# Re-scheduling of a hand-synchronised conditioned-FFN kernel: conditioning-matrix build, bias seeding of the PSUM accumulators, weight-quantisation interleave and the output tail

A Trainium2 kernel in raw Bass, reviewed for correctness before it was run.

## The reference

~~~python
import numpy as np
import jax
import jax.numpy as jnp
def _softmax(x, axis=-1):
    return jax.nn.softmax(x, axis=axis)
def _gelu(x):
    return jax.nn.gelu(x, approximate=True)
def _silu(x):
    return jax.nn.silu(x)
def _sigmoid(x):
    return jax.nn.sigmoid(x)
def _layernorm(x, axis=-1, eps=1e-05):
    m = jnp.mean(x, axis=axis, keepdims=True)
    v = jnp.var(x, axis=axis, keepdims=True)
    return (x - m) / jnp.sqrt(v + eps)
def _scatter_add(tgt, idx, src, axis=0):
    return tgt.at[idx].add(src)
def _segment_sum(src, seg, n):
    return jax.ops.segment_sum(src, seg, n)
kernel_name = 'mk_adaln_ffn_d1_seqx_r8_cbd707'
def setup_inputs(seed: int=0):
    np.random.seed(seed)
    _w = jnp.asarray
    def _rec_inputs():
        import jax
        import jax.numpy as jnp
        _rk = jax.random.key(seed)
        x = -0.000125 + 0.9999 * jax.random.normal(jax.random.fold_in(_rk, 1), (32, 32, 256), jnp.float32)
        _lenS = 32 - jax.random.randint(jax.random.fold_in(_rk, 7), (32,), 0, max(1, 32 // 4) + 1, jnp.int32)
        _lenS2 = 32 - jax.random.randint(jax.random.fold_in(_rk, 8), (32,), 0, max(1, 32 // 4) + 1, jnp.int32)
        itok_B_0_7 = jax.random.randint(jax.random.fold_in(_rk, 11), (32,), 0, 8, jnp.int32)
        fside_8xS_0 = -0.00162727 + 0.0609077 * jax.random.normal(jax.random.fold_in(_rk, 12), (8, 32), jnp.float32)
        return (x, itok_B_0_7, fside_8xS_0)
    x, itok_B_0_7, fside_8xS_0 = _rec_inputs()
    def _L0_cond_setup():
        import jax, jax.numpy as jnp
        import numpy as np
        B, C, T = (64, 32, 256)
        D, N = (32, 8)
        key = jax.random.key(seed)
        k_x, k_s, k_w, k_b = jax.random.split(key, 4)
        scale = 1.0 / np.sqrt(C)
        x = jax.random.normal(k_x, (B, C, T), dtype=jnp.float32)
        subjects = jax.random.randint(k_s, (B,), 0, N, dtype=jnp.int64)
        weights = jax.random.normal(k_w, (N, C, D), dtype=jnp.float32) * scale
        bias = jax.random.normal(k_b, (N, D), dtype=jnp.float32) * scale
        return {'x': x, 'subjects': subjects, 'weights': weights, 'bias': bias}
    _L0_cond_all = _L0_cond_setup()
    _L0_cond_in = {k: v for k, v in _L0_cond_all.items() if k in ('weights',)}
    del _L0_cond_all
    def _L0_ffn_setup():
        import jax, jax.numpy as jnp
        import numpy as np
        B, S, H, I = (1, 64, 256, 768)
        def _quantized_matmul(x, w, scale):
            wq = w.astype(jnp.float8_e4m3fn).astype(x.dtype)
            y = jnp.einsum('bsi,io->bso', x, wq)
            return y * scale
        key = jax.random.key(seed)
        ks = jax.random.split(key, 7)
        return {'x': jax.random.normal(ks[0], (B, S, H), dtype=jnp.float32), 'gate_w': jax.random.normal(ks[1], (H, I), dtype=jnp.float32) * 0.02, 'up_w': jax.random.normal(ks[2], (H, I), dtype=jnp.float32) * 0.02, 'down_w': jax.random.normal(ks[3], (I, H), dtype=jnp.float32) * 0.02, 'gate_scale': jax.random.uniform(ks[4], (I,), dtype=jnp.float32, minval=0.5, maxval=1.5), 'up_scale': jax.random.uniform(ks[5], (I,), dtype=jnp.float32, minval=0.5, maxval=1.5), 'down_scale': jax.random.uniform(ks[6], (H,), dtype=jnp.float32, minval=0.5, maxval=1.5)}
    _L0_ffn_all = _L0_ffn_setup()
    _L0_ffn_in = {k: v for k, v in _L0_ffn_all.items() if k in ('gate_w', 'up_w', 'down_w', 'gate_scale', 'up_scale', 'down_scale')}
    del _L0_ffn_all
    return {'x': x, 'itok_B_0_7': itok_B_0_7, 'fside_8xS_0': fside_8xS_0, 'L0_cond_weights': _L0_cond_in['weights'], 'L0_ffn_gate_w': _L0_ffn_in['gate_w'], 'L0_ffn_up_w': _L0_ffn_in['up_w'], 'L0_ffn_down_w': _L0_ffn_in['down_w'], 'L0_ffn_gate_scale': _L0_ffn_in['gate_scale'], 'L0_ffn_up_scale': _L0_ffn_in['up_scale'], 'L0_ffn_down_scale': _L0_ffn_in['down_scale']}
def reference(x, itok_B_0_7, fside_8xS_0, L0_cond_weights, L0_ffn_gate_w, L0_ffn_up_w, L0_ffn_down_w, L0_ffn_gate_scale, L0_ffn_up_scale, L0_ffn_down_scale):
    import jax
    import jax.numpy as jnp
    def _L0_cond_ref(x, subjects, weights, bias):
        import jax, jax.numpy as jnp
        import numpy as np
        B, C, T = (64, 32, 256)
        D, N = (32, 8)
        w = weights[subjects]
        b = bias[subjects]
        out = jnp.einsum('bct,bcd->bdt', x, w)
        out = out + b[:, :, None]
        return out
    def _L0_ffn_ref(x, gate_w, up_w, down_w, gate_scale, up_scale, down_scale):
        import jax, jax.numpy as jnp
        import numpy as np
        B, S, H, I = (1, 64, 256, 768)
        def _quantized_matmul(x, w, scale):
            wq = w.astype(jnp.float8_e4m3fn).astype(x.dtype)
            y = jnp.einsum('bsi,io->bso', x, wq)
            return y * scale
        gate = jax.nn.silu(_quantized_matmul(x, gate_w, gate_scale))
        up = _quantized_matmul(x, up_w, up_scale)
        fuse = gate * up
        return _quantized_matmul(fuse, down_w, down_scale)
    x = x + _L0_ffn_ref(_L0_cond_ref(x, itok_B_0_7, L0_cond_weights, fside_8xS_0), L0_ffn_gate_w, L0_ffn_up_w, L0_ffn_down_w, L0_ffn_gate_scale, L0_ffn_up_scale, L0_ffn_down_scale)
    return x
_drawn_inputs = setup_inputs
def setup_inputs(seed=0):
    import zlib
    import numpy as np
    out = dict(_drawn_inputs(seed))
    spreads = {}
    factors = {'fside_8xS_0': 8.0,
     'L0_ffn_gate_scale': 5.005,
     'L0_ffn_up_scale': 5.915,
     'L0_ffn_down_scale': 5.704}
    for name, (base, spread) in spreads.items():
        noise = np.random.default_rng([zlib.crc32(name.encode()), seed]).standard_normal(out[name].shape)
        drawn = base * np.exp(spread * noise) if base else spread * noise
        out[name] = jnp.asarray(drawn.astype(out[name].dtype))
    for name, factor in factors.items():
        out[name] = (out[name] * factor).astype(out[name].dtype)
    return out
~~~

## The kernel before

This version passed the check below.

~~~python
from contextlib import ExitStack
import concourse.bass as bass
from concourse import mybir
ALU = mybir.AluOpType
ACT = mybir.ActivationFunctionType
BF16 = mybir.dt.bfloat16
F32 = mybir.dt.float32
F32R = mybir.dt.float32r
I32 = mybir.dt.int32
U32 = mybir.dt.uint32
P = 128
def adaln_ffn(
    nc: bass.Bass,
    x: bass.AP,
    subjects: bass.AP,
    consts: bass.AP,
    weights: bass.AP,
    x_by_time: bass.AP,
    out: bass.AP,
):
    _, _, GH, T = x.shape
    C = D = 32
    B = out.shape[1] // D
    N = 8
    J = P // C
    G = B // J
    KC = T // P
    IC = weights.shape[0]
    HALVES = 2
    TOK = B * D // HALVES
    TB = T // P
    GU = 2 * KC * P
    WCOL = GU + T
    STEPS = IC * HALVES
    LAG = 2
    SLOTS = 4
    BITS = 3
    PAIRS = N // 2
    LAST = 2
    LO_ROW = 32
    WARM = (8, 2, 1, 1)
    PIECES = [slice(q * TOK // LAST, (q + 1) * TOK // LAST) for q in range(LAST)]
    STEP = [(i, n) for i in range(IC - 2) for n in range(HALVES)] + [(i, n) for n in range(HALVES)
                                                                     for i in range(IC - 2, IC)]
    HALF_DONE = [max(s for s, (_, m) in enumerate(STEP) if m == n) for n in range(HALVES)]
    assert TOK == 512 and B * C == G * P and weights.shape[2] == WCOL
    EXPONENT = 0x7F800000
    LEAST = 2.0 ** -6
    BELOW = 1.0 - 2.0 ** -15
    SHIFT = 2.0 ** (23 - 3)
    BIAS = N * D
    SCALES = BIAS + D
    CONSTS = SCALES + 2 * IC + TB
    FLAT = G
    out_rows = out.rearrange("(b p) c -> p b c", p=P)
    with ExitStack() as ctx:
        def sb(name, shape, dt=F32):
            return ctx.enter_context(nc.sbuf_tensor(name, shape, dt))
        def ps(name, shape):
            return ctx.enter_context(nc.psum_tensor(name, shape, F32))
        def sem(name):
            return ctx.enter_context(nc.semaphore(name))
        x_sb = sb("x_sb", [P, G, T])
        subj_i = sb("subj_i", [P, G + B], I32)
        const_in = sb("const_in", [P, CONSTS])
        cond_rep = const_in[:, 0:BIAS].rearrange("p (q e d) -> p q e d", e=2, d=D)
        bias_in = const_in[:, BIAS:BIAS + D]
        scale_col = const_in[:, SCALES:SCALES + 2 * IC]
        down_col = const_in[:, SCALES + 2 * IC:CONSTS]
        w_in = sb("w_in", [P, IC, WCOL])
        w_big = sb("w_big", [P, IC, WCOL])
        w_q = sb("w_q", [P, IC, WCOL], F32R)
        bit_of = sb("bit_of", [P, BITS], I32)
        iota_p = sb("iota_p", [P, 1])
        big_least = sb("big_least", [P, 1])
        warm = sb("warm", [P, P], BF16)
        ones_f = sb("ones_f", [P, P])
        ones_r = sb("ones_r", [P, P], F32R)
        pick_b = sb("pick_b", [P, B])
        cond_bd = sb("cond_bd", [P, G, P])
        tree_sb = sb("tree_sb", [P, TOK])
        bits_sb = sb("bits_sb", [P, BITS, G], I32)
        bias_r = sb("bias_r", [P, D], F32R)
        bias_tok = sb("bias_tok", [P, B, D], F32R)
        h_hi = sb("h_hi", [P, HALVES, KC, TOK], F32R)
        h_lo = sb("h_lo", [P, HALVES, KC, TOK], F32R)
        silu = sb("silu", [P, 2, TOK])
        fuse = sb("fuse", [P, SLOTS, TOK])
        f_hi = sb("f_hi", [P, SLOTS, TOK], F32R)
        f_lo = sb("f_lo", [P, SLOTS, TOK], F32R)
        x_tok = sb("x_tok", [P, TB, HALVES, TOK])
        y_sc = sb("y_sc", [P, TOK])
        res = sb("res", [P, TB, HALVES, TOK])
        acc = ps("acc", [P, 4, 512])
        gu = ps("gu", [P, 2, 2, 512])
        warm_ps = gu[:, 0, 0]
        gu_flat = gu.rearrange("p s w c -> p (s w c)")
        tree = [t.rearrange("p (q g d) -> p q g d", g=GH, d=D) for t in (gu_flat[:, 512 + 256:1024 + 256], tree_sb)]
        bits_ps = acc[:, 3, 0:BITS * G].bitcast(I32).rearrange("p (k g) -> p k g", g=G)
        subj_in = sem("subj_in")
        const_ld = sem("const_ld")
        x_tok_ld = sem("x_tok_ld")
        x_ld = [sem(f"x_ld{n}") for n in range(HALVES)]
        w_ld = [sem(f"w_ld{i}") for i in range(IC)]
        w_down_ld = sem("w_down_ld")
        warm_set = sem("warm_set")
        iota_made = sem("iota_made")
        ones_set = sem("ones_set")
        least_set = sem("least_set")
        bit_set = sem("bit_set")
        bd_zeroed = sem("bd_zeroed")
        bits_made = sem("bits_made")
        bias_pick_made = sem("bias_pick_made")
        tree_even = [sem(f"tree_even{n}") for n in range(HALVES)]
        tree_level = [sem(f"tree_level{n}") for n in range(HALVES)]
        cond_placed = [sem(f"cond_placed{n}") for n in range(HALVES)]
        bias_hi_made = sem("bias_hi_made")
        bias_lo_made = sem("bias_lo_made")
        bias_placed = sem("bias_placed")
        ones_made = sem("ones_made")
        h_made = sem("h_made")
        h_hi_made = sem("h_hi_made")
        h_lo_made = sem("h_lo_made")
        quant_power = sem("quant_power")
        quant_big = sem("quant_big")
        sum_dve = sem("sum_dve")
        sum_pool = sem("sum_pool")
        quant_dve = sem("quant_dve")
        quant_pool = sem("quant_pool")
        gate_made = sem("gate_made")
        up_made = sem("up_made")
        silu_made = sem("silu_made")
        fuse_made = sem("fuse_made")
        f_hi_made = sem("f_hi_made")
        f_lo_made = sem("f_lo_made")
        down_made = sem("down_made")
        y_made = sem("y_made")
        y_scaled = sem("y_scaled")
        res_dve = sem("res_dve")
        res_pool = sem("res_pool")
        stored = sem("stored")
        block = ctx.enter_context(nc.Block())
        BIGS = ((0, 0, GU), (1, 0, WCOL), (0, GU, WCOL)) + tuple((i, 0, WCOL) for i in range(2, IC))
        DVE_PIECES = ((0, 0, GU), (0, GU, WCOL), (2, 0, WCOL), (1, GU, WCOL)) + tuple((i, 0, WCOL) for i in range(3, IC))
        POOL_PIECES = ((1, 0, GU),)
        def big_count(i, lo):
            return 1 + [b for b, (t, l, h) in enumerate(BIGS) if t == i and l <= lo < h][0]
        def wait_quant(eng, i, lo):
            for pieces, done in ((DVE_PIECES, quant_dve), (POOL_PIECES, quant_pool)):
                for e, (t, l, h) in enumerate(pieces):
                    if t == i and l <= lo < h:
                        eng.wait_ge(done, e + 1)
        @block.sync
        def _(sp):
            def load_x(n):
                sp.dma_start(x_sb[:, n * GH:(n + 1) * GH], x[n]).then_inc(x_ld[n], 16)
            def load_w(i):
                sp.dma_start(w_in[:, i], weights[i]).then_inc(w_ld[i], 16)
            sp.dma_start(const_in[:], consts).then_inc(const_ld, 16)
            load_x(0)
            sp.dma_start(w_in[:, 0, 0:GU], weights[0, :, 0:GU]).then_inc(w_ld[0], 16)
            load_x(1)
            load_w(1)
            sp.dma_start(w_in[:, 0, GU:WCOL], weights[0, :, GU:WCOL]).then_inc(w_down_ld, 16)
            for i in range(2, IC):
                load_w(i)
            sp.dma_start(x_tok[:], x_by_time.rearrange("(b p) (n c) -> p b n c", p=P, n=HALVES)).then_inc(x_tok_ld, 16)
            def store(b, lo, hi):
                sp.dma_start(out_rows[:, b, lo:hi], res[:, b].rearrange("p n c -> p (n c)")[:, lo:hi]).then_inc(stored, 16)
            sp.wait_ge(res_dve, 1)
            store(0, 0, TOK)
            sp.wait_ge(res_pool, 1)
            store(1, 0, TOK)
            sp.wait_ge(res_dve, 2)
            store(0, TOK, 2 * TOK)
            sp.wait_ge(res_dve, 4)
            store(1, TOK + TOK // 2, 2 * TOK)
            sp.wait_ge(stored, 16 * 5)
        @block.scalar
        def _(act):
            act.dma_start(subj_i[:], subjects).then_inc(subj_in, 16)
            def big(b):
                i, lo, hi = BIGS[b]
                act.wait_ge(quant_power, b + 1)
                nc.scalar.activation(w_big[:, i, lo:hi], w_big[:, i, lo:hi], ACT.Relu, bias=big_least[:],
                                     scale=BELOW * SHIFT).then_inc(quant_big, 1)
            nc.scalar.preload_act_table(ACT.Silu)
            act.wait_ge(const_ld, 16)
            nc.scalar.copy(tree[0][:, 2:PAIRS], cond_rep[:, 2:PAIRS, 0].unsqueeze(2).to_broadcast([P, 2, GH, D])
                           ).then_inc(tree_even[0], 1)
            nc.scalar.copy(tree[1], cond_rep[:, :, 0].unsqueeze(2).to_broadcast([P, PAIRS, GH, D])
                           ).then_inc(tree_even[1], 1)
            def place(n):
                groups = slice(n * GH, (n + 1) * GH)
                act.wait_ge(tree_level[n], BITS)
                for j in range(0, 2):
                    rows = slice(j * C, (j + 1) * C)
                    nc.scalar.copy(cond_bd[rows, groups, j * D:(j + 1) * D],
                                   tree[n][rows, 0]).then_inc(cond_placed[n], 1)
            def high_of_h(n, k):
                act.wait_ge(h_made, KC * n + k + 1)
                nc.scalar.copy(h_hi[:, n, k], acc[:, KC * n + k]).then_inc(h_hi_made, 1)
            act.wait_ge(bd_zeroed, 1)
            act.wait_ge(least_set, 1)
            place(0)
            high_of_h(0, 0)
            big(0)
            high_of_h(0, 1)
            big(1)
            high_of_h(1, 0)
            high_of_h(1, 1)
            def silu_of(s, q=0, cols=slice(0, TOK)):
                act.wait_ge(gate_made, s + q + 1)
                if s >= 2:
                    act.wait_ge(fuse_made, s - 1)
                i = STEP[s][0]
                nc.scalar.activation(silu[:, s % 2, cols], gu[:, (s + q) % 2, 0, cols], ACT.Silu,
                                     scale=scale_col[:, i:i + 1]).then_inc(silu_made, 1)
            def round_of(s, q=0, cols=slice(0, TOK)):
                act.wait_ge(fuse_made, s + q + 1)
                if s >= SLOTS:
                    act.wait_ge(down_made, s - SLOTS + 1)
                nc.scalar.copy(f_hi[:, s % SLOTS, cols], fuse[:, s % SLOTS, cols]).then_inc(f_hi_made, 1)
            for s in range(STEPS - 1):
                silu_of(s)
                if s == 0:
                    big(2)
                round_of(s)
                if s in (1, 2):
                    big(s + 2)
                elif s in (4, 5):
                    big(s + 1)
            act.wait_ge(down_made, HALF_DONE[0] + 1)
            nc.scalar.activation(y_sc[:], acc[:, 1], ACT.Copy, scale=down_col[:, 1:2]).then_inc(y_scaled, 1)
            for q in range(LAST):
                silu_of(STEPS - 1, q, PIECES[q])
            for q in range(LAST):
                round_of(STEPS - 1, q, PIECES[q])
            act.wait_ge(res_dve, 3)
            act.dma_start(out_rows[:, 1, TOK:TOK + TOK // 2], res[:, 1, 1, 0:TOK // 2]).then_inc(stored, 16)
        @block.gpsimd
        def _(pool):
            nc.gpsimd.iota(iota_p[:], [[0, 1]], base=0, channel_multiplier=1,
                           allow_small_or_imprecise_dtypes=True).then_inc(iota_made, 1)
            pool.wait_ge(iota_made, 1)
            nc.gpsimd.iota(iota_p[LO_ROW:2 * LO_ROW], [[0, 1]], base=0, channel_multiplier=1,
                           allow_small_or_imprecise_dtypes=True).then_inc(iota_made, 1)
            pool.wait_ge(iota_made, 2)
            pool.wait_ge(const_ld, 16)
            nc.gpsimd.tensor_copy(bias_r[:], bias_in).then_inc(bias_hi_made, 1)
            pool.wait_ge(bias_hi_made, 1)
            nc.gpsimd.tensor_tensor(bias_r[LO_ROW:2 * LO_ROW], bias_in[LO_ROW:2 * LO_ROW],
                                    bias_r[LO_ROW:2 * LO_ROW].bitcast(F32), ALU.subtract).then_inc(bias_lo_made, 1)
            pool.wait_ge(bias_pick_made, 1)
            pool.wait_ge(bias_lo_made, 1)
            for n in range(HALVES):
                batches = slice(n * TOK // D, (n + 1) * TOK // D)
                shape = [P, TOK // D, D]
                nc.gpsimd.tensor_tensor(bias_tok[:, batches], pick_b[:, batches].unsqueeze(2).to_broadcast(shape),
                                        bias_r[:].bitcast(F32).unsqueeze(1).to_broadcast(shape),
                                        ALU.mult).then_inc(bias_placed, 1)
            pool.wait_ge(bd_zeroed, 1)
            pool.wait_ge(bias_placed, HALVES)
            pool.wait_ge(tree_level[1], BITS)
            for j in range(J):
                rows = slice(j * C, (j + 1) * C)
                nc.gpsimd.tensor_copy(cond_bd[rows, GH:G, j * D:(j + 1) * D], tree[1][rows, 0]
                                      ).then_inc(cond_placed[1], 1)
            pool.wait_ge(cond_placed[1], J)
            for e, (i, lo, hi) in enumerate(POOL_PIECES):
                pool.wait_ge(quant_big, big_count(i, lo))
                nc.gpsimd.tensor_tensor(w_in[:, i, lo:hi], w_in[:, i, lo:hi], w_big[:, i, lo:hi],
                                        ALU.add).then_inc(sum_pool, 1)
                pool.wait_ge(sum_pool, e + 1)
                nc.gpsimd.tensor_tensor(w_q[:, i, lo:hi], w_in[:, i, lo:hi], w_big[:, i, lo:hi],
                                        ALU.subtract).then_inc(quant_pool, 1)
            pool.wait_ge(x_tok_ld, 16)
            pool.wait_ge(y_scaled, 1)
            nc.gpsimd.tensor_tensor(res[:, 1, 0], y_sc[:], x_tok[:, 1, 0], ALU.add).then_inc(res_pool, 1)
        @block.vector
        def _(dve):
            def power(i, lo=0, hi=WCOL):
                dve.wait_ge(w_down_ld if i == 0 and lo == GU else w_ld[i], 16)
                nc.vector.tensor_scalar(w_big[:, i, lo:hi].bitcast(U32), w_in[:, i, lo:hi].bitcast(U32), EXPONENT,
                                        0, ALU.bitwise_and, ALU.bitwise_or).then_inc(quant_power, 1)
            def add_big(e):
                i, lo, hi = DVE_PIECES[e]
                dve.wait_ge(quant_big, big_count(i, lo))
                nc.vector.tensor_tensor(w_in[:, i, lo:hi], w_in[:, i, lo:hi], w_big[:, i, lo:hi],
                                        ALU.add).then_inc(sum_dve, 1)
            def take_big(e):
                i, lo, hi = DVE_PIECES[e]
                dve.wait_ge(sum_dve, e + 1)
                nc.vector.tensor_tensor(w_q[:, i, lo:hi], w_in[:, i, lo:hi], w_big[:, i, lo:hi],
                                        ALU.subtract).then_inc(quant_dve, 1)
            nc.vector.memset(warm[:].bitcast(U32), 0).then_inc(warm_set, 1)
            nc.vector.memset(ones_f[:], 1.0).then_inc(ones_set, 1)
            nc.vector.memset(big_least[:], LEAST * SHIFT).then_inc(least_set, 1)
            for k in range(BITS):
                nc.vector.memset(bit_of[:, k:k + 1], 1 << k).then_inc(bit_set, 1)
            nc.vector.memset(cond_bd[:], 0.0).then_inc(bd_zeroed, 1)
            dve.wait_ge(ones_set, 1)
            nc.vector.tensor_copy(ones_r[:], ones_f[:]).then_inc(ones_made, 1)
            dve.wait_ge(subj_in, 16)
            dve.wait_ge(bit_set, BITS)
            for bits in (bits_ps, bits_sb):
                nc.vector.tensor_tensor(bits[:], subj_i[:, 0:G].unsqueeze(1).to_broadcast([P, BITS, G]),
                                        bit_of[:].unsqueeze(2).to_broadcast([P, BITS, G]),
                                        ALU.bitwise_and).then_inc(bits_made, 1)
            dve.wait_ge(iota_made, 2)
            nc.vector.tensor_tensor(pick_b[:], subj_i[:, FLAT:FLAT + B], iota_p[:].to_broadcast([P, B]),
                                    ALU.is_equal).then_inc(bias_pick_made, 1)
            def select(n):
                groups = slice(n * GH, (n + 1) * GH)
                for k in range(BITS):
                    left = PAIRS >> k
                    if k == 0:
                        dve.wait_ge(tree_even[n], 2 - n)
                        to = tree[n]
                        data = cond_rep[:, :, 1].unsqueeze(2).to_broadcast([P, PAIRS, GH, D])
                    else:
                        dve.wait_ge(tree_level[n], k)
                        step = 1 << (k - 1)
                        to = tree[n][:, 0:PAIRS:2 * step]
                        data = tree[n][:, step:PAIRS:2 * step]
                    mask = (bits_sb if n == 0 and k > 0 else bits_ps)[:, k, groups].unsqueeze(1).unsqueeze(3).to_broadcast([P, left, GH, D])
                    nc.vector.copy_predicated(to, mask, data).then_inc(tree_level[n], 1)
            def place(n):
                groups = slice(n * GH, (n + 1) * GH)
                dve.wait_ge(tree_level[n], BITS)
                for j in range(2, J):
                    rows = slice(j * C, (j + 1) * C)
                    nc.vector.tensor_copy(cond_bd[rows, groups, j * D:(j + 1) * D],
                                          tree[n][rows, 0]).then_inc(cond_placed[n], 1)
            dve.wait_ge(const_ld, 16)
            nc.vector.tensor_copy(tree[0][:, 0:2], cond_rep[:, 0:2, 0].unsqueeze(2).to_broadcast([P, 2, GH, D])
                                  ).then_inc(tree_even[0], 1)
            dve.wait_ge(bits_made, 2)
            select(0)
            dve.wait_ge(bd_zeroed, 1)
            place(0)
            select(1)
            def rest_of_h(n, k):
                dve.wait_ge(h_hi_made, KC * n + k + 1)
                nc.vector.tensor_tensor(h_lo[:, n, k], acc[:, KC * n + k], h_hi[:, n, k].bitcast(F32),
                                        ALU.subtract).then_inc(h_lo_made, 1)
            power(0, 0, GU)
            rest_of_h(0, 0)
            power(1)
            add_big(0)
            take_big(0)
            rest_of_h(0, 1)
            rest_of_h(1, 0)
            rest_of_h(1, 1)
            power(0, GU, WCOL)
            def fuse_of(s, q=0, cols=slice(0, TOK)):
                dve.wait_ge(up_made, s + q + 1)
                dve.wait_ge(silu_made, s + q + 1)
                if s >= SLOTS:
                    dve.wait_ge(f_lo_made, s - SLOTS + 1)
                i = STEP[s][0]
                nc.vector.scalar_tensor_tensor(
                    fuse[:, s % SLOTS, cols], gu[:, (s + q) % 2, 1, cols], scale_col[:, IC + i:IC + i + 1],
                    silu[:, s % 2, cols], ALU.mult, ALU.mult).then_inc(fuse_made, 1)
            def rest_of(s, q=0, cols=slice(0, TOK)):
                dve.wait_ge(f_hi_made, s + q + 1)
                if s >= SLOTS:
                    dve.wait_ge(down_made, s - SLOTS + 1)
                nc.vector.tensor_tensor(f_lo[:, s % SLOTS, cols], fuse[:, s % SLOTS, cols],
                                        f_hi[:, s % SLOTS, cols].bitcast(F32),
                                        ALU.subtract).then_inc(f_lo_made, 1)
            def finish(n, b, cols=slice(0, TOK)):
                nc.vector.scalar_tensor_tensor(res[:, b, n, cols], acc[:, TB * n + b, cols], down_col[:, b:b + 1],
                                               x_tok[:, b, n, cols], ALU.mult, ALU.add).then_inc(res_dve, 1)
            for s in range(STEPS - 1):
                fuse_of(s)
                if s == 0:
                    add_big(1)
                elif s == 1:
                    power(2)
                elif s == 2:
                    take_big(2)
                elif s == 3:
                    add_big(4)
                elif s == 4:
                    power(4)
                elif s == 5:
                    add_big(5)
                elif s == 6:
                    add_big(6)
                rest_of(s)
                if s == 0:
                    take_big(1)
                elif s == 1:
                    power(3)
                    add_big(2)
                elif s == 2:
                    add_big(3)
                    take_big(3)
                elif s == 3:
                    take_big(4)
                elif s == 4:
                    power(5)
                elif s == 5:
                    take_big(5)
                elif s == 6:
                    take_big(6)
            dve.wait_ge(x_tok_ld, 16)
            dve.wait_ge(down_made, HALF_DONE[0] + 1)
            finish(0, 0)
            for q in range(LAST):
                fuse_of(STEPS - 1, q, PIECES[q])
            for q in range(LAST):
                rest_of(STEPS - 1, q, PIECES[q])
            dve.wait_ge(y_made, 1)
            finish(1, 0)
            dve.wait_ge(y_made, 2)
            for cols in PIECES:
                finish(1, 1, cols)
        @block.tensor
        def _(pe):
            def keep_warm(count):
                for _ in range(count):
                    nc.tensor.matmul(warm_ps, warm[:], warm[:].unsqueeze(1).to_broadcast([P, TOK // P, P]), start=True, stop=True)
            pe.wait_ge(warm_set, 1)
            keep_warm(WARM[0])
            for k in range(BITS):
                pe.wait_ge(tree_level[0], k + 1)
                keep_warm(WARM[k + 1])
            for n in range(HALVES):
                pe.wait_ge(cond_placed[n], J)
                pe.wait_ge(x_ld[n], 16)
                for k in range(KC):
                    bank = acc[:, KC * n + k]
                    for g in range(GH):
                        nc.tensor.matmul(bank[:, g * P:(g + 1) * P], x_sb[:, n * GH + g, k * P:(k + 1) * P],
                                         cond_bd[:, n * GH + g], start=(g == 0), stop=False,
                                         skip_group_check=True)
                    if k == 0:
                        pe.wait_ge(ones_made, 1)
                        pe.wait_ge(bias_placed, n + 1)
                    nc.tensor.matmul(bank, ones_r[:], bias_tok[:, n * TOK // D:(n + 1) * TOK // D],
                                     start=False, stop=True, skip_group_check=True).then_inc(h_made, 1)
            GU_ORDER = (((0, 0), (1, 0), (0, 1), (1, 1)), ((0, 0), (0, 1), (1, 0), (1, 1)))
            def gate_up(s, q=0, cols=slice(0, TOK)):
                i, n = STEP[s]
                if s >= 2:
                    pe.wait_ge(silu_made, s + q - 1)
                wait_quant(pe, i, 0)
                for v, part in GU_ORDER[s < 2]:
                    h, h_sem = ((h_hi, h_hi_made), (h_lo, h_lo_made))[v]
                    if part == 1 and v == 0 and s >= 2:
                        pe.wait_ge(fuse_made, s + q - 1)
                    for k in range(KC):
                        if s < 2:
                            pe.wait_ge(h_sem, KC * n + k + 1)
                        col = (part * KC + k) * P
                        last = nc.tensor.matmul(gu[:, (s + q) % 2, part, cols], w_q[:, i, col:col + P],
                                                h[:, n, k, cols], start=(v == 0 and k == 0),
                                                stop=(v == 1 and k == KC - 1))
                    if v == 1:
                        last.then_inc((gate_made, up_made)[part], 1)
            def down_block(s, v, b, cols=slice(0, TOK)):
                i, n = STEP[s]
                return nc.tensor.matmul(acc[:, TB * n + b, cols], w_q[:, i, GU + b * P:GU + (b + 1) * P],
                                        (f_hi, f_lo)[v][:, s % SLOTS, cols], start=(i == 0 and v == 0),
                                        stop=(i == IC - 1 and v == 1), skip_group_check=True)
            def down(s):
                wait_quant(pe, STEP[s][0], GU)
                for v, part_made in enumerate((f_hi_made, f_lo_made)):
                    pe.wait_ge(part_made, s + 1)
                    for b in range(TB):
                        last = down_block(s, v, b)
                last.then_inc(down_made, 1)
            for s in range(STEPS - 1):
                gate_up(s)
                if s >= LAG:
                    down(s - LAG)
            down(STEPS - 1 - LAG)
            for q in range(LAST):
                gate_up(STEPS - 1, q, PIECES[q])
            down(STEPS - 2)
            s = STEPS - 1
            wait_quant(pe, STEP[s][0], GU)
            for q in range(LAST - 1):
                for v, part_made in enumerate((f_hi_made, f_lo_made)):
                    pe.wait_ge(part_made, s + q + 1)
                    for b in range(TB):
                        down_block(s, v, b, PIECES[q])
            pe.wait_ge(f_hi_made, STEPS + LAST - 1)
            down_block(s, 0, 0, PIECES[LAST - 1])
            pe.wait_ge(f_lo_made, STEPS + LAST - 1)
            down_block(s, 1, 0, PIECES[LAST - 1]).then_inc(y_made, 1)
            down_block(s, 0, 1, PIECES[LAST - 1])
            down_block(s, 1, 1, PIECES[LAST - 1]).then_inc(y_made, 1)
def _layouts(inputs):
    import numpy as np
    x = np.asarray(inputs["x"])
    subjects = np.asarray(inputs["itok_B_0_7"]).reshape(-1)
    bias = np.asarray(inputs["fside_8xS_0"])
    cond = np.asarray(inputs["L0_cond_weights"])
    gate, up, down = (np.asarray(inputs[f"L0_ffn_{n}_w"]) for n in ("gate", "up", "down"))
    scales = [np.asarray(inputs[f"L0_ffn_{n}_scale"]) for n in ("gate", "up")]
    b, c, t = x.shape
    n, _, d = cond.shape
    j = P // c
    g = b // j
    kc, ic = t // P, gate.shape[1] // P
    halves = x.reshape(2, g // 2, j, c, t).transpose(0, 2, 3, 1, 4).reshape(2, P, g // 2, t)
    own = np.repeat(subjects.reshape(g, j).T, c, axis=0)
    subj = np.concatenate([own, np.tile(subjects[None], (P, 1))], axis=1)
    cond_rows = np.tile(cond.transpose(1, 0, 2).reshape(c, n * d), (j, 1))
    bias_rows = np.zeros((P, d), bias.dtype)
    bias_rows[0:n] = bias
    bias_rows[32:32 + n] = bias
    scales.append(np.asarray(inputs["L0_ffn_down_scale"]))
    scale_cols = np.concatenate([s.reshape(-1, P).T for s in scales], axis=1)
    consts = np.concatenate([cond_rows, bias_rows, scale_cols], axis=1)
    parts = [w.reshape(kc, P, ic, P).transpose(2, 1, 0, 3).reshape(ic, P, kc * P) for w in (gate, up)]
    weights = np.concatenate([*parts, down.reshape(ic, P, t)], axis=2)
    return {"x": halves, "subjects": subj, "consts": consts, "weights": weights,
            "x_by_time": x.reshape(b * c, t).T}
def kernel(**inputs):
    import numpy as _np
    import concourse.bacc as _bacc
    from concourse import mybir as _mybir
    from concourse.bass_utils import run_bass_kernel_spmd as _run
    nc = _bacc.Bacc("TRN2", target_bir_lowering=False, num_devices=1)
    arrays, args = {}, []
    for name, a in _layouts(inputs).items():
        a = _np.ascontiguousarray(a)
        arrays[f"in_{name}_dram"] = a
        args.append(nc.dram_tensor(f"in_{name}_dram", a.shape, _mybir.dt.from_np(a.dtype), kind="ExternalInput").ap())
    b, c, t = _np.asarray(inputs["x"]).shape
    args.append(nc.dram_tensor("out_0_dram", (t, b * c), _mybir.dt.float32, kind="ExternalOutput").ap())
    adaln_ffn(nc, *args)
    r = _run(nc, [arrays], core_ids=[0])
    return _np.ascontiguousarray(r.results[0]["out_0_dram"].T).reshape(b, c, t)
~~~

## The change

The kernel selects a per-batch 32x32 conditioning matrix and bias, applies them, and runs a gated FFN whose weights are rounded to fp8 values on chip, adding the input at the end. The revision starts each conditioning bank with the bias matmul, so bias work runs before the selected matrices are ready, and shares the second half's placement between ScalarE and GpSimd. It splits the GpSimd quantisation so that gate columns are released before up columns. It also reorders the last down-projections, with separate semaphores for the two halves.

~~~diff
--- before.py
+++ after.py
@@ -37,13 +37,12 @@
     BITS = 3
     PAIRS = N // 2
     LAST = 2
     LO_ROW = 32
-    WARM = (8, 2, 1, 1)
+    WARM = 9
     PIECES = [slice(q * TOK // LAST, (q + 1) * TOK // LAST) for q in range(LAST)]
     STEP = [(i, n) for i in range(IC - 2) for n in range(HALVES)] + [(i, n) for n in range(HALVES)
                                                                      for i in range(IC - 2, IC)]
-    HALF_DONE = [max(s for s, (_, m) in enumerate(STEP) if m == n) for n in range(HALVES)]
     assert TOK == 512 and B * C == G * P and weights.shape[2] == WCOL
     EXPONENT = 0x7F800000
     LEAST = 2.0 ** -6
     BELOW = 1.0 - 2.0 ** -15
@@ -94,10 +93,10 @@
         acc = ps("acc", [P, 4, 512])
         gu = ps("gu", [P, 2, 2, 512])
         warm_ps = gu[:, 0, 0]
         gu_flat = gu.rearrange("p s w c -> p (s w c)")
-        tree = [t.rearrange("p (q g d) -> p q g d", g=GH, d=D) for t in (gu_flat[:, 512 + 256:1024 + 256], tree_sb)]
-        bits_ps = acc[:, 3, 0:BITS * G].bitcast(I32).rearrange("p (k g) -> p k g", g=G)
+        tree = [t.rearrange("p (q g d) -> p q g d", g=GH, d=D) for t in (gu_flat[:, 512:1024], tree_sb)]
+        bits_ps = gu[:, 1, 1, 0:BITS * G].bitcast(I32).rearrange("p (k g) -> p k g", g=G)
         subj_in = sem("subj_in")
         const_ld = sem("const_ld")
         x_tok_ld = sem("x_tok_ld")
         x_ld = [sem(f"x_ld{n}") for n in range(HALVES)]
@@ -133,34 +132,41 @@
         fuse_made = sem("fuse_made")
         f_hi_made = sem("f_hi_made")
         f_lo_made = sem("f_lo_made")
         down_made = sem("down_made")
-        y_made = sem("y_made")
+        y0_made = sem("y0_made")
+        y1_made = sem("y1_made")
         y_scaled = sem("y_scaled")
         res_dve = sem("res_dve")
         res_pool = sem("res_pool")
         stored = sem("stored")
         block = ctx.enter_context(nc.Block())
         BIGS = ((0, 0, GU), (1, 0, WCOL), (0, GU, WCOL)) + tuple((i, 0, WCOL) for i in range(2, IC))
         DVE_PIECES = ((0, 0, GU), (0, GU, WCOL), (2, 0, WCOL), (1, GU, WCOL)) + tuple((i, 0, WCOL) for i in range(3, IC))
-        POOL_PIECES = ((1, 0, GU),)
+        POOL_PIECES = ((1, 0, GU // 2), (1, GU // 2, GU))
+        ACT_BLOCKS = ((0, 1), (0, 1))
+        POOL_BLOCKS = ((), (2, 3))
+        DVE_BLOCKS = ((2, 3), ())
         def big_count(i, lo):
             return 1 + [b for b, (t, l, h) in enumerate(BIGS) if t == i and l <= lo < h][0]
         def wait_quant(eng, i, lo):
             for pieces, done in ((DVE_PIECES, quant_dve), (POOL_PIECES, quant_pool)):
                 for e, (t, l, h) in enumerate(pieces):
                     if t == i and l <= lo < h:
                         eng.wait_ge(done, e + 1)
+        def block_of(n, j):
+            rows = slice(j * C, (j + 1) * C)
+            return cond_bd[rows, n * GH:(n + 1) * GH, j * D:(j + 1) * D], tree[n][rows, 0]
         @block.sync
         def _(sp):
             def load_x(n):
                 sp.dma_start(x_sb[:, n * GH:(n + 1) * GH], x[n]).then_inc(x_ld[n], 16)
             def load_w(i):
                 sp.dma_start(w_in[:, i], weights[i]).then_inc(w_ld[i], 16)
             sp.dma_start(const_in[:], consts).then_inc(const_ld, 16)
             load_x(0)
+            load_x(1)
             sp.dma_start(w_in[:, 0, 0:GU], weights[0, :, 0:GU]).then_inc(w_ld[0], 16)
-            load_x(1)
             load_w(1)
             sp.dma_start(w_in[:, 0, GU:WCOL], weights[0, :, GU:WCOL]).then_inc(w_down_ld, 16)
             for i in range(2, IC):
                 load_w(i)
@@ -168,15 +174,13 @@
             def store(b, lo, hi):
                 sp.dma_start(out_rows[:, b, lo:hi], res[:, b].rearrange("p n c -> p (n c)")[:, lo:hi]).then_inc(stored, 16)
             sp.wait_ge(res_dve, 1)
             store(0, 0, TOK)
-            sp.wait_ge(res_pool, 1)
-            store(1, 0, TOK)
             sp.wait_ge(res_dve, 2)
             store(0, TOK, 2 * TOK)
-            sp.wait_ge(res_dve, 4)
-            store(1, TOK + TOK // 2, 2 * TOK)
-            sp.wait_ge(stored, 16 * 5)
+            sp.wait_ge(res_dve, 3)
+            store(1, TOK, 2 * TOK)
+            sp.wait_ge(stored, 16 * 4)
         @block.scalar
         def _(act):
             act.dma_start(subj_i[:], subjects).then_inc(subj_in, 16)
             def big(b):
@@ -185,31 +189,28 @@
                 nc.scalar.activation(w_big[:, i, lo:hi], w_big[:, i, lo:hi], ACT.Relu, bias=big_least[:],
                                      scale=BELOW * SHIFT).then_inc(quant_big, 1)
             nc.scalar.preload_act_table(ACT.Silu)
             act.wait_ge(const_ld, 16)
-            nc.scalar.copy(tree[0][:, 2:PAIRS], cond_rep[:, 2:PAIRS, 0].unsqueeze(2).to_broadcast([P, 2, GH, D])
-                           ).then_inc(tree_even[0], 1)
-            nc.scalar.copy(tree[1], cond_rep[:, :, 0].unsqueeze(2).to_broadcast([P, PAIRS, GH, D])
-                           ).then_inc(tree_even[1], 1)
+            for n in range(HALVES):
+                nc.scalar.copy(tree[n], cond_rep[:, :, 0].unsqueeze(2).to_broadcast([P, PAIRS, GH, D])
+                               ).then_inc(tree_even[n], 1)
             def place(n):
-                groups = slice(n * GH, (n + 1) * GH)
                 act.wait_ge(tree_level[n], BITS)
-                for j in range(0, 2):
-                    rows = slice(j * C, (j + 1) * C)
-                    nc.scalar.copy(cond_bd[rows, groups, j * D:(j + 1) * D],
-                                   tree[n][rows, 0]).then_inc(cond_placed[n], 1)
+                for j in ACT_BLOCKS[n]:
+                    nc.scalar.copy(*block_of(n, j)).then_inc(cond_placed[n], 1)
             def high_of_h(n, k):
                 act.wait_ge(h_made, KC * n + k + 1)
                 nc.scalar.copy(h_hi[:, n, k], acc[:, KC * n + k]).then_inc(h_hi_made, 1)
             act.wait_ge(bd_zeroed, 1)
             act.wait_ge(least_set, 1)
             place(0)
             high_of_h(0, 0)
+            place(1)
             big(0)
             high_of_h(0, 1)
-            big(1)
             high_of_h(1, 0)
             high_of_h(1, 1)
+            big(1)
             def silu_of(s, q=0, cols=slice(0, TOK)):
                 act.wait_ge(gate_made, s + q + 1)
                 if s >= 2:
                     act.wait_ge(fuse_made, s - 1)
@@ -224,21 +225,23 @@
             for s in range(STEPS - 1):
                 silu_of(s)
                 if s == 0:
                     big(2)
+                elif s == 3:
+                    big(4)
                 round_of(s)
-                if s in (1, 2):
-                    big(s + 2)
+                if s == 1:
+                    big(3)
                 elif s in (4, 5):
                     big(s + 1)
-            act.wait_ge(down_made, HALF_DONE[0] + 1)
-            nc.scalar.activation(y_sc[:], acc[:, 1], ACT.Copy, scale=down_col[:, 1:2]).then_inc(y_scaled, 1)
             for q in range(LAST):
                 silu_of(STEPS - 1, q, PIECES[q])
             for q in range(LAST):
                 round_of(STEPS - 1, q, PIECES[q])
-            act.wait_ge(res_dve, 3)
-            act.dma_start(out_rows[:, 1, TOK:TOK + TOK // 2], res[:, 1, 1, 0:TOK // 2]).then_inc(stored, 16)
+            act.wait_ge(y0_made, 2)
+            nc.scalar.activation(y_sc[:], acc[:, 1], ACT.Copy, scale=down_col[:, 1:2]).then_inc(y_scaled, 1)
+            act.wait_ge(res_pool, 1)
+            act.dma_start(out_rows[:, 1, 0:TOK], res[:, 1, 0]).then_inc(stored, 16)
         @block.gpsimd
         def _(pool):
             nc.gpsimd.iota(iota_p[:], [[0, 1]], base=0, channel_multiplier=1,
                            allow_small_or_imprecise_dtypes=True).then_inc(iota_made, 1)
@@ -252,21 +255,21 @@
             nc.gpsimd.tensor_tensor(bias_r[LO_ROW:2 * LO_ROW], bias_in[LO_ROW:2 * LO_ROW],
                                     bias_r[LO_ROW:2 * LO_ROW].bitcast(F32), ALU.subtract).then_inc(bias_lo_made, 1)
             pool.wait_ge(bias_pick_made, 1)
             pool.wait_ge(bias_lo_made, 1)
-            for n in range(HALVES):
+            def place_bias(n):
                 batches = slice(n * TOK // D, (n + 1) * TOK // D)
                 shape = [P, TOK // D, D]
                 nc.gpsimd.tensor_tensor(bias_tok[:, batches], pick_b[:, batches].unsqueeze(2).to_broadcast(shape),
                                         bias_r[:].bitcast(F32).unsqueeze(1).to_broadcast(shape),
                                         ALU.mult).then_inc(bias_placed, 1)
+            for n in range(HALVES):
+                place_bias(n)
             pool.wait_ge(bd_zeroed, 1)
             pool.wait_ge(bias_placed, HALVES)
             pool.wait_ge(tree_level[1], BITS)
-            for j in range(J):
-                rows = slice(j * C, (j + 1) * C)
-                nc.gpsimd.tensor_copy(cond_bd[rows, GH:G, j * D:(j + 1) * D], tree[1][rows, 0]
-                                      ).then_inc(cond_placed[1], 1)
+            for j in POOL_BLOCKS[1]:
+                nc.gpsimd.tensor_copy(*block_of(1, j)).then_inc(cond_placed[1], 1)
             pool.wait_ge(cond_placed[1], J)
             for e, (i, lo, hi) in enumerate(POOL_PIECES):
                 pool.wait_ge(quant_big, big_count(i, lo))
                 nc.gpsimd.tensor_tensor(w_in[:, i, lo:hi], w_in[:, i, lo:hi], w_big[:, i, lo:hi],
@@ -314,9 +317,9 @@
                 groups = slice(n * GH, (n + 1) * GH)
                 for k in range(BITS):
                     left = PAIRS >> k
                     if k == 0:
-                        dve.wait_ge(tree_even[n], 2 - n)
+                        dve.wait_ge(tree_even[n], 1)
                         to = tree[n]
                         data = cond_rep[:, :, 1].unsqueeze(2).to_broadcast([P, PAIRS, GH, D])
                     else:
                         dve.wait_ge(tree_level[n], k)
@@ -324,32 +327,25 @@
                         to = tree[n][:, 0:PAIRS:2 * step]
                         data = tree[n][:, step:PAIRS:2 * step]
                     mask = (bits_sb if n == 0 and k > 0 else bits_ps)[:, k, groups].unsqueeze(1).unsqueeze(3).to_broadcast([P, left, GH, D])
                     nc.vector.copy_predicated(to, mask, data).then_inc(tree_level[n], 1)
-            def place(n):
-                groups = slice(n * GH, (n + 1) * GH)
-                dve.wait_ge(tree_level[n], BITS)
-                for j in range(2, J):
-                    rows = slice(j * C, (j + 1) * C)
-                    nc.vector.tensor_copy(cond_bd[rows, groups, j * D:(j + 1) * D],
-                                          tree[n][rows, 0]).then_inc(cond_placed[n], 1)
             dve.wait_ge(const_ld, 16)
-            nc.vector.tensor_copy(tree[0][:, 0:2], cond_rep[:, 0:2, 0].unsqueeze(2).to_broadcast([P, 2, GH, D])
-                                  ).then_inc(tree_even[0], 1)
             dve.wait_ge(bits_made, 2)
             select(0)
             dve.wait_ge(bd_zeroed, 1)
-            place(0)
+            dve.wait_ge(tree_level[0], BITS)
+            for j in DVE_BLOCKS[0]:
+                nc.vector.tensor_copy(*block_of(0, j)).then_inc(cond_placed[0], 1)
             select(1)
             def rest_of_h(n, k):
                 dve.wait_ge(h_hi_made, KC * n + k + 1)
                 nc.vector.tensor_tensor(h_lo[:, n, k], acc[:, KC * n + k], h_hi[:, n, k].bitcast(F32),
                                         ALU.subtract).then_inc(h_lo_made, 1)
             power(0, 0, GU)
             rest_of_h(0, 0)
-            power(1)
             add_big(0)
             take_big(0)
+            power(1)
             rest_of_h(0, 1)
             rest_of_h(1, 0)
             rest_of_h(1, 1)
             power(0, GU, WCOL)
@@ -368,32 +364,36 @@
                     dve.wait_ge(down_made, s - SLOTS + 1)
                 nc.vector.tensor_tensor(f_lo[:, s % SLOTS, cols], fuse[:, s % SLOTS, cols],
                                         f_hi[:, s % SLOTS, cols].bitcast(F32),
                                         ALU.subtract).then_inc(f_lo_made, 1)
-            def finish(n, b, cols=slice(0, TOK)):
-                nc.vector.scalar_tensor_tensor(res[:, b, n, cols], acc[:, TB * n + b, cols], down_col[:, b:b + 1],
-                                               x_tok[:, b, n, cols], ALU.mult, ALU.add).then_inc(res_dve, 1)
+            def finish(n, b):
+                nc.vector.scalar_tensor_tensor(res[:, b, n], acc[:, TB * n + b], down_col[:, b:b + 1],
+                                               x_tok[:, b, n], ALU.mult, ALU.add).then_inc(res_dve, 1)
             for s in range(STEPS - 1):
                 fuse_of(s)
                 if s == 0:
                     add_big(1)
                 elif s == 1:
                     power(2)
                 elif s == 2:
                     take_big(2)
+                    power(3)
                 elif s == 3:
                     add_big(4)
                 elif s == 4:
                     power(4)
                 elif s == 5:
                     add_big(5)
                 elif s == 6:
                     add_big(6)
+                elif s == STEPS - 2:
+                    dve.wait_ge(x_tok_ld, 16)
+                    dve.wait_ge(y0_made, 1)
+                    finish(0, 0)
                 rest_of(s)
                 if s == 0:
                     take_big(1)
                 elif s == 1:
-                    power(3)
                     add_big(2)
                 elif s == 2:
                     add_big(3)
                     take_big(3)
@@ -404,51 +404,48 @@
                 elif s == 5:
                     take_big(5)
                 elif s == 6:
                     take_big(6)
-            dve.wait_ge(x_tok_ld, 16)
-            dve.wait_ge(down_made, HALF_DONE[0] + 1)
-            finish(0, 0)
             for q in range(LAST):
                 fuse_of(STEPS - 1, q, PIECES[q])
             for q in range(LAST):
                 rest_of(STEPS - 1, q, PIECES[q])
-            dve.wait_ge(y_made, 1)
-            finish(1, 0)
-            dve.wait_ge(y_made, 2)
-            for cols in PIECES:
-                finish(1, 1, cols)
+            for b in range(TB):
+                dve.wait_ge(y1_made, b + 1)
+                finish(1, b)
         @block.tensor
         def _(pe):
             def keep_warm(count):
                 for _ in range(count):
                     nc.tensor.matmul(warm_ps, warm[:], warm[:].unsqueeze(1).to_broadcast([P, TOK // P, P]), start=True, stop=True)
-            pe.wait_ge(warm_set, 1)
-            keep_warm(WARM[0])
-            for k in range(BITS):
-                pe.wait_ge(tree_level[0], k + 1)
-                keep_warm(WARM[k + 1])
-            for n in range(HALVES):
+            def bias_of(n):
+                pe.wait_ge(ones_made, 1)
+                pe.wait_ge(bias_placed, n + 1)
+                for k in range(KC):
+                    nc.tensor.matmul(acc[:, KC * n + k], ones_r[:], bias_tok[:, n * TOK // D:(n + 1) * TOK // D],
+                                     start=True, stop=False, skip_group_check=True)
+            def condition(n):
                 pe.wait_ge(cond_placed[n], J)
                 pe.wait_ge(x_ld[n], 16)
                 for k in range(KC):
-                    bank = acc[:, KC * n + k]
                     for g in range(GH):
-                        nc.tensor.matmul(bank[:, g * P:(g + 1) * P], x_sb[:, n * GH + g, k * P:(k + 1) * P],
-                                         cond_bd[:, n * GH + g], start=(g == 0), stop=False,
-                                         skip_group_check=True)
-                    if k == 0:
-                        pe.wait_ge(ones_made, 1)
-                        pe.wait_ge(bias_placed, n + 1)
-                    nc.tensor.matmul(bank, ones_r[:], bias_tok[:, n * TOK // D:(n + 1) * TOK // D],
-                                     start=False, stop=True, skip_group_check=True).then_inc(h_made, 1)
+                        last = nc.tensor.matmul(acc[:, KC * n + k, g * P:(g + 1) * P],
+                                                x_sb[:, n * GH + g, k * P:(k + 1) * P], cond_bd[:, n * GH + g],
+                                                start=False, stop=(g == GH - 1), skip_group_check=True)
+                    last.then_inc(h_made, 1)
+            pe.wait_ge(warm_set, 1)
+            keep_warm(WARM)
+            for n in range(HALVES):
+                bias_of(n)
+                condition(n)
             GU_ORDER = (((0, 0), (1, 0), (0, 1), (1, 1)), ((0, 0), (0, 1), (1, 0), (1, 1)))
             def gate_up(s, q=0, cols=slice(0, TOK)):
                 i, n = STEP[s]
                 if s >= 2:
                     pe.wait_ge(silu_made, s + q - 1)
-                wait_quant(pe, i, 0)
                 for v, part in GU_ORDER[s < 2]:
+                    if v == 0:
+                        wait_quant(pe, i, part * KC * P)
                     h, h_sem = ((h_hi, h_hi_made), (h_lo, h_lo_made))[v]
                     if part == 1 and v == 0 and s >= 2:
                         pe.wait_ge(fuse_made, s + q - 1)
                     for k in range(KC):
@@ -471,29 +468,36 @@
                     pe.wait_ge(part_made, s + 1)
                     for b in range(TB):
                         last = down_block(s, v, b)
                 last.then_inc(down_made, 1)
+            def down_times(s, b):
+                pe.wait_ge(f_lo_made, s + 1)
+                down_block(s, 0, b)
+                return down_block(s, 1, b)
             for s in range(STEPS - 1):
                 gate_up(s)
                 if s >= LAG:
                     down(s - LAG)
-            down(STEPS - 1 - LAG)
+            s = STEPS - 1
+            for i in (IC - 2, IC - 1):
+                wait_quant(pe, i, GU)
+            down_times(s - 2, 0).then_inc(y0_made, 1)
             for q in range(LAST):
-                gate_up(STEPS - 1, q, PIECES[q])
-            down(STEPS - 2)
-            s = STEPS - 1
-            wait_quant(pe, STEP[s][0], GU)
-            for q in range(LAST - 1):
-                for v, part_made in enumerate((f_hi_made, f_lo_made)):
-                    pe.wait_ge(part_made, s + q + 1)
-                    for b in range(TB):
-                        down_block(s, v, b, PIECES[q])
-            pe.wait_ge(f_hi_made, STEPS + LAST - 1)
-            down_block(s, 0, 0, PIECES[LAST - 1])
-            pe.wait_ge(f_lo_made, STEPS + LAST - 1)
-            down_block(s, 1, 0, PIECES[LAST - 1]).then_inc(y_made, 1)
-            down_block(s, 0, 1, PIECES[LAST - 1])
-            down_block(s, 1, 1, PIECES[LAST - 1]).then_inc(y_made, 1)
+                gate_up(s, q, PIECES[q])
+            down_times(s - 2, 1).then_inc(y0_made, 1)
+            down_times(s - 1, 0)
+            pe.wait_ge(f_hi_made, s + 1)
+            down_block(s, 0, 0, PIECES[0])
+            pe.wait_ge(f_lo_made, s + 1)
+            down_block(s, 1, 0, PIECES[0])
+            pe.wait_ge(f_hi_made, s + 2)
+            down_block(s, 0, 0, PIECES[1])
+            down_times(s - 1, 1)
+            pe.wait_ge(f_lo_made, s + 2)
+            down_block(s, 1, 0, PIECES[1]).then_inc(y1_made, 1)
+            for v in range(2):
+                last = down_block(s, v, 1)
+            last.then_inc(y1_made, 1)
 def _layouts(inputs):
     import numpy as np
     x = np.asarray(inputs["x"])
     subjects = np.asarray(inputs["itok_B_0_7"]).reshape(-1)
~~~

## The check

The check is the build for the chip, then a run in the instruction-level simulator with its race detector on. The run must end, and the outputs must be finite and agree with the reference within bounds. The ways it can end:

A. it passes
B. a data race: two accesses to the same memory (SBUF, PSUM or DRAM) that nothing orders, a PSUM bank conflict among them
C. a semaphore race: a wait that different increments can meet, or an increment or clear that is not ordered with a wait and can change what the wait sees
D. deadlock or hang: instructions wait on each other for ever, whether the build finds the cycle, the simulator stops, or the run times out
E. NaN or inf turns up in an output or on the way
F. wrong values: finite, but they differ from the reference by more than the check allows
G. a read of memory that was never written or still holds another tile's data, or an access out of bounds
H. the build refuses the kernel: no space, an operand or instruction that the hardware rules do not allow, or a check of the builder such as low-precision accumulation
I. the chip stops the program with an error

## The review, before the run

Constants: GH=4, KC=2, IC=6, GU=512, STEPS=12. The last steps are s=8 (4,0), 9 (5,0), 10 (4,1), 11 (5,1).

**PSUM moves.** `tree[0]` is now `gu_flat[:, 512:1024]`, exactly bank `gu[:,0,1]`, and 512 = 4·4·32 fits the rearrange. `bits_ps` is in `gu[:,1,1]`, and warm-up writes `gu[:,0,0]`. These are three different banks.
- `gate_up(0)` overwrites the tree only after `cond_placed[0]` reaches 4, which follows every tree read.
- `gate_up(1)` overwrites the bits after `cond_placed[1]` reaches 4, which follows `tree_level[1]`=3 and so the last mask read.
- `bias_of(1)` writes acc banks 2 and 3 early. The mask has left bank 3, so nothing collides.
- ScalarE and VectorE read `tree[0]` together on partitions 0–63 and 64–127. These are different quadrants, which the Trainium skill's PSUM page says may share a bank. The old version did the same.

**Bias first.** `start=True` covers all 512 columns and 128 partitions, so every written bit is set and the `start=False` condition matmuls add. The two k values use different banks. Only the g=3 slice carries `stop=True`, yet ScalarE reads the whole bank. The PSUM page says the last-matmul flag has no observable effect, and the calls use `skip_group_check=True`. `h_made` fires on the last matmul of each bank.

**Placement counts.** `cond_placed[0]` gets 2 (ScalarE) + 2 (VectorE). `cond_placed[1]` gets 2 (ScalarE) + 2 (GpSimd). All waits ask for the full 4. `tree_even[n]` gets one increment and one wait value. GpSimd reads only `tree_sb`, which is SBUF.

**Quantisation order.** `quant_power` runs (0,GU part), 1, (0,down part), 2, 3, 4, 5, matching `BIGS`. ScalarE issues `big` 0 to 6 in order.
- `add_big(2)` needs `quant_big` 4, from `big(3)` after `round_of(1)`; its power came before `rest_of(1)`.
- `add_big(4)` at s=3 needs `big(4)`, which sits before `round_of(3)` and needs `power(3)` from VectorE's s=2. There is no cycle.
- `add_big(5)` and `add_big(6)` use `big(5)` and `big(6)` from the previous steps.
- For i=1, gate waits `quant_pool` 1 and up waits 2, with columns 0–255 and 256–511 as `col` uses them. Down waits `quant_dve` 4.

**Start-up order.** ScalarE does `high_of_h(0,0)`, `place(1)`, `big(0)`. `place(1)` needs only `select(1)`, which VectorE issues before `power(0,0,GU)`. `big(1)` after `high_of_h(1,1)` waits for `power(1)`, which depends only on earlier work.

**Tail.** `down_made` now ends at 9 (s=0–8). Its largest wait is 8, by s=11 for slot 3, last used by s=7.
- VectorE waits `y0_made` 1 at s=10 before `rest_of(10)`. TensorE's `down_times(9,0)` needs only `f_lo_made` 10 from `rest_of(9)`, so it proceeds.
- Waiting only for `f_lo_made` covers f_hi, because `rest_of` waits `f_hi_made` first.
- Bank 0 gets no write after `y0_made` 1, nor bank 1 after 2. Bank 2 gets none after `y1_made` 1, while bank 3 is completed.
- Bank 2 receives both pieces of both parts of s=11. Bank 3 receives s=10, then both parts at full width.
- `gate_up(11,1)` needs `silu_made` and `fuse_made` 11, both produced before anything waits on it.
- ScalarE scales bank 1 after `round_of(11)`, GpSimd adds, and ScalarE stores. No earlier engine needs that result.

**Stores.** `res_dve` 1, 2, 3 match `finish(0,0)`, `finish(1,0)`, `finish(1,1)`. Three SP stores and one ACT store give 64, as waited. The output regions are disjoint.

**Numerics and names.** Only the order of adding the bias changes. `HALF_DONE` and `y_made` have no remaining users.

Least trust: the read of a condition bank whose first 384 columns never saw `stop=True`.

A 89%, B 3%, C 1%, D 2%, E 1%, F 1%, G 1%, H 2%, I 0%.
Forecast: A.

## The result

The version passed the check. It also gave the right result on a Trainium2 chip.

## Why

No run with a part left out is shown. The pass and the chip result show that the version works; the reasons below are read from the code, and each slip is marked as not run.

**Bias first in the bank.** `bias_of` writes all 512 columns of each bank with `start=True, stop=False`. The condition matmuls follow on the same engine with `start=False`, so they add to the bias. By the Trainium skill's page on PSUM, a start flag clears the written bits of the whole bank. Had `start=(g == 0)` stayed in `condition`, the g=0 matmul would have cleared the written bits of all 512 columns. All four slices would then have overwritten the bias: finite, wrong values (not run). Only the g=3 slice carries `stop=True`. The same page says that flag has no observable effect, and the calls pass `skip_group_check=True`. The pass shows that this build and simulator accept it.

**The move of the mask.** `bits_ps` used to lie in acc bank 3, which `bias_of(1)` now writes after `condition(0)`. VectorE issues the n=0 placements before `select(1)`, so nothing orders `bias_of(1)` after the mask reads of `select(1)`. Left in bank 3, the mask could have been overwritten while in use (not run). In `gu[:, 1, 1]` the first matmul is from `gate_up(1)`. That comes after `pe.wait_ge(cond_placed[1], J)`, and every one of those four increments follows `tree_level[1]` reaching 3. The tree fills `gu[:, 0, 1]` alone and the warm-up writes `gu[:, 0, 0]`, so the tree, the mask and the warm-up lie in three different banks.

**Who places which block.** `ACT_BLOCKS`, `POOL_BLOCKS` and `DVE_BLOCKS` give four increments for each half. `tree[0]` is PSUM, and `POOL_BLOCKS[0]` is empty, so of the two trees GpSimd reads only `tree_sb`. In the placements ScalarE reads partitions 0–63 of `tree[0]` and VectorE reads 64–127, which are different quadrants.

**The split quantisation.** GpSimd now finishes weight block 1 in columns 0–255 and then 256–511. TensorE waits `wait_quant(pe, i, part * KC * P)`, so up waits for `quant_pool` 2. The old single `wait_quant(pe, i, 0)` would have waited only for 1, leaving the up columns unordered with the second subtraction (not run).

**The early finish.** In code order VectorE runs `rest_of(9)`, then `fuse_of(10)`, then waits for `y0_made` 1, then runs `rest_of(10)`. TensorE signals `y0_made` 1 after `down_times(9, 0)`, which needs `f_lo_made` 10, made by `rest_of(9)`. The chain closes before VectorE's wait. If the product placed before that signal had been step 10's, it would have needed `f_lo_made` 11 from `rest_of(10)`. VectorE would then have waited for TensorE and TensorE for VectorE (not run).

**Slots and banks at the end.** Steps 8 to 11 use slots 0 to 3, so delaying `down_times(9, 1)` past `gate_up(11)` reads slot 1 intact. `down_made` ends at 9 and the largest wait is 8. Each output bank gets its last write before its signal, and later matmuls go to other banks.

**Stores.** Three stores from sync and one from ScalarE give 64, as `sp.wait_ge(stored, 16 * 4)` asks. The old factor of 5 would never have been met (not run).

The evidence does not settle how much slack each order has, or whether the version is faster.

## On a chip

A simulator pass leaves open whether the silicon treats the written bits, the partly flagged accumulation groups and the simultaneous ScalarE and VectorE reads of different quadrants of one bank in the same way. The Trainium skill's page on PSUM supports all three, and the Trainium2 result agrees for the run reported; it does not show how results vary over repeated runs.

## The review in hindsight

The forecast of A was right. The step that decided it was "`start=True` covers all 512 columns and 128 partitions, so every written bit is set and the `start=False` condition matmuls add", together with the check that "The mask has left bank 3, so nothing collides".

The tail was closed by naming the producer of each count: "TensorE's `down_times(9,0)` needs only `f_lo_made` 10 from `rest_of(9)`". TensorE's earlier waits, in `gate_up(10)`, `down(8)` and the two `wait_quant` calls, also ask only for work that VectorE and ScalarE issue before that point, so the new VectorE wait cannot close a cycle.

The place named as least trusted, the columns that "never saw `stop=True`", held. It was a fair choice, since the old code put `stop=True` on a full-bank matmul.

One thing the review left unsaid is that each `copy_predicated` still has at most one of mask and data in PSUM; the tree and the mask moved only inside PSUM, so the old pattern carries over. The line `mask = (bits_sb if n == 0 and k > 0 else bits_ps)` shows it: the SBUF mask is used just where the data lies in PSUM.

## What to carry to other kernels

When the matmul that opens a PSUM bank changes, check that, among the accumulation groups open there at once in one quadrant, just the first matmul issued carries a start, that each later matmul finds the written bits of its columns as it needs them (set to add, clear to overwrite), and that no scratch data still lives in a bank that is now written earlier. When a producer is split into pieces, check that each consumer waits for the piece that holds its own columns. When work is moved forward in an engine's stream with a new wait, name the instruction that meets the wait and show that neither it nor anything ahead of it in its own engine's stream needs something issued after the wait.
